# A change to a kernel

A Trainium2 kernel in Tile. Each change is traced through the code before it is run; then its result is given, and at the end why.

## The inputs

The reference program's inputs, by name, type and shape:

~~~text
L0_attn_x: float32 [16, 256, 128]
L0_attn_Wq: float32 [128, 128]
L0_attn_bq: float32 [128]
L0_attn_Wk: float32 [128, 32]
L0_attn_bk: float32 [32]
L0_attn_Wv: float32 [128, 32]
L0_attn_bv: float32 [32]
L0_attn_Wo: float32 [128, 128]
L0_attn_bo: float32 [128]
L0_attn_g1: float32 [128]
L0_attn_b1: float32 [128]
L0_attn_Wf1: float32 [128, 512]
L0_attn_bf1: float32 [512]
L0_attn_Wf2: float32 [512, 128]
L0_attn_bf2: float32 [128]
L0_attn_g2: float32 [128]
L0_attn_b2: float32 [128]
L0_ffn_gate_w: float32 [8, 128]
L0_ffn_w1: float32 [8, 448, 128]
L0_ffn_w2: float32 [8, 128, 448]
L0_ffn_w3: float32 [8, 448, 128]
~~~

## The kernel

This version passes the check below.

~~~python
from contextlib import ExitStack, contextmanager
import numpy as np
import concourse.bass as bass
import concourse.tile as tile
from concourse import mybir
from concourse._compat import with_exitstack
from concourse.bass import ts
from concourse.masks import make_identity
F32 = mybir.dt.float32
BF16 = mybir.dt.bfloat16
F16 = mybir.dt.float16
I32 = mybir.dt.int32
AF = mybir.ActivationFunctionType
ALU = mybir.AluOpType
AX = mybir.AxisListType
B, T, D = 16, 256, 128
H, KVH, HD = 16, 4, 8
GRP = H // KVH
WIN = 32
DFF = 512
E, F = 8, 448
EPS = 1e-5
JITTER2 = 0.02
NEG = -(2.0**100)
BELOW_ALL = -3e38
P = 128
R = 2
NB = B // R
BT = R * T // P
NU = 2
UT = NB // NU * BT
SB = T // WIN
GD = KVH * HD
KEYS = 2 * WIN
NFC = 4
FT = F - 3 * P
NDF = DFF // P
NTOK = B * T
TT = NTOK // P
TOP = 2
NSLOT = TOP * TT + E - 1
SG = 4
ROW = D + 2
WEXP = 2 * F + NFC * D
WQ, WK, WKS, WV = 0, 256, 320, 384
NW = 416
COLS = ["g1", "b1", "g2", "b2"]
def _packs(*groups):
    out = []
    for g in groups:
        parts, c0 = {}, 0
        for name, *shape in g:
            parts[name] = (c0, shape)
            c0 += int(np.prod(shape))
        out.append({"parts": parts, "width": c0})
    return out
PACKS = _packs(
    [
        ("gate", 32), ("cols", len(COLS)), ("first", E), ("lower", P), ("tile_start", NSLOT),
        ("keep", E * UT), ("spare", NSLOT), ("lanes", P), ("numbers", TT),
    ],
    [("wall", NW), ("tabq", T), ("cosk", T), ("sink", T), ("qbias", 7), ("kmask", 2 * KVH)],
    [("oh", P), ("mk", 6 * P)],
    [("wo", GRP, D), ("bo", D), ("bf2", D), ("wf1", DFF), ("bf1", NDF), ("wf2", NDF, D)],
)
@with_exitstack
def attn_moe_kernel(ctx: ExitStack, tc: tile.TileContext, a: dict, out: bass.AP):
    nc = tc.nc
    const = ctx.enter_context(tc.tile_pool(name="const", bufs=1))
    sb = ctx.enter_context(tc.tile_pool(name="sb", bufs=2))
    sm = ctx.enter_context(tc.tile_pool(name="sm", bufs=3))
    dram = ctx.enter_context(tc.tile_pool(name="dram", bufs=1, space=bass.MemoryType.DRAM))
    pa = ctx.enter_context(tc.tile_pool(name="pa", bufs=5, space=bass.MemoryType.PSUM))
    ph = ctx.enter_context(tc.tile_pool(name="ph", bufs=2, space=bass.MemoryType.PSUM))
    py = ctx.enter_context(tc.tile_pool(name="py", bufs=1, space=bass.MemoryType.PSUM))
    def bc(ap, axis, n):
        shape = list(ap.shape)
        shape.insert(axis, n)
        return ap.unsqueeze(axis).to_broadcast(shape)
    def bank(name):
        return pa.tile([P, 512], F32, tag="pa", name=name)
    def half(r):
        return slice(64 * r, 64 * r + 64)
    def quarter(r):
        return slice(32 * r, 32 * r + 32)
    x_blk = a["x"].rearrange("b t d -> (b t) d").rearrange("(n c p) d -> n p c d", c=BT, p=P)
    out_blk = out[0:NTOK].rearrange("(n c p) d -> n p c d", c=BT, p=P)
    packs = {}
    def pack(k, where):
        t = where.tile(
            [P, PACKS[k]["width"]], F32, tag="pr" if where is sb else f"pack{k}", name=f"pack{k}",
            bufs=3 if where is sb else 1,
        )
        nc.sync.dma_start(t, a[f"pack{k}"])
        for name, (c0, shape) in PACKS[k]["parts"].items():
            v = t[:, c0 : c0 + int(np.prod(shape))]
            if len(shape) == 2:
                v = v.rearrange("p (a b) -> p a b", b=shape[1])
            packs[name] = v
    xs = [sb.tile([P, BT, D], F32, tag="x", name=f"x_{n}", bufs=NB) for n in range(NB)]
    for n in range(NB):
        nc.sync.dma_start(xs[n], x_blk[n])
        if n == 1:
            pack(0, const)
    pack(1, const)
    pack(2, sb)
    pack(3, const)
    gate, cols, first, lower = (packs[k] for k in ("gate", "cols", "first", "lower"))
    tile_start, keep, spare = (packs[k] for k in ("tile_start", "keep", "spare"))
    numbers = packs["numbers"]
    wall, tabq, cosk, sink = (packs[k] for k in ("wall", "tabq", "cosk", "sink"))
    qbias, kmask = packs["qbias"], packs["kmask"]
    wo, bo, bf2 = packs["wo"], packs["bo"], packs["bf2"]
    wf1, bf1, wf2 = packs["wf1"], packs["bf1"], packs["wf2"]
    ident = const.tile([P, P], F32, tag="ident", name="ident")
    make_identity(nc, ident)
    ones = const.tile([P, P], F32, tag="ones", name="ones")
    nc.vector.memset(ones, 1.0)
    eps = const.tile([P, 2], F32, tag="eps", name="eps")
    nc.vector.memset(eps[:, 0:1], EPS)
    nc.vector.memset(eps[:, 1:2], EPS * EPS)
    power = const.tile([P, BT], F32, tag="power", name="power")
    nc.vector.memset(power, -0.5)
    def col(name):
        k = COLS.index(name)
        return cols[:, k : k + 1]
    table = dram.tile([NTOK, ROW], F32, tag="table", name="table")
    adds = [
        nc.sync.dma_start(
            out.rearrange("(c p) d -> p c d", p=P), bc(bf2, 1, TT + 1)
        )
    ]
    def add(i):
        tc.add_manual_dep(
            i.ins, adds[-1].ins.name,
            mybir.DependencyInfo(mybir.DependencyClass.Sync, mybir.DependencyReason.DATA),
            reason="they may share rows",
        )
        adds.append(i)
    def stats(src, n, name):
        st = sm.tile([P, n, 6], F32, tag=f"ln_st{n}", name=f"st_{name}")
        mv = sm.tile([P, n, 2], F32, tag=f"ln_mv{n}", name=f"mv_{name}")
        for t in range(n):
            nc.vector.bn_stats(st[:, t, :], src(t))
        for t in range(n):
            nc.vector.bn_aggr(mv[:, t, :], st[:, t, :])
        return mv
    def small(n, tag, name):
        return sm.tile([P, n], F32, tag=f"ln_{tag}{n}", name=f"{tag}_{name}")
    def behind(*found):
        stack = ExitStack()
        for i in found:
            stack.enter_context(tc.issue_after(i))
        return stack
    @contextmanager
    def in_order():
        traced = nc.cur_bb.bb.instructions
        ahead = traced[-1]
        yield
        start = next(k for k in reversed(range(len(traced))) if traced[k] is ahead) + 1
        for i in traced[start:]:
            e = i.engine
            if e not in (mybir.EngineType.PE, mybir.EngineType.DVE, mybir.EngineType.Activation):
                continue
            if e in ends:
                tc.add_manual_dep(
                    i, ends[e].name,
                    mybir.DependencyInfo(
                        mybir.DependencyClass.NoSync, mybir.DependencyReason.DATA
                    ),
                    reason="in_order",
                )
            ends[e] = i
    ends = {}
    def normed(dst, src, scale, shift, name):
        rows = sb.tile([P, BT, D], F32, tag="rows", name=f"rows_{name}", bufs=4)
        for t in range(BT):
            nc.scalar.activation(
                rows[:, t, :], src(t), AF.Identity,
                bias=shift[:, t : t + 1], scale=scale[:, t : t + 1],
            )
        yield
        pt = bank(f"pt_{name}")
        for t in range(BT):
            nc.tensor.transpose(pt[:, ts(t, P)], rows[:, t, :], ident)
        nc.scalar.copy(dst, pt)
    sg = const.tile([P, TT], F32, tag="sg", name="sg")
    counts = const.tile([P, NU, E], F32, tag="counts", name="counts")
    hots = const.tile([P, TOP, TT, E], F32, tag="hots", name="hots")
    places = const.tile([P, TT, E], F32, tag="places", name="places")
    number_of = const.tile([P, TT], F16, tag="number_of", name="number_of")
    found_at = {}
    nT = [None] * NB
    xns, norm, routed = {}, {}, {}
    def tokens(n):
        return lambda t: xs[n][:, t, :]
    def moments(u):
        n = UT
        st = sm.tile([P, n, 6], F32, tag="st_all", name=f"st_{u}", bufs=2)
        for t in range(n):
            nc.vector.bn_stats(st[:, t, :], xs[(u * UT + t) // BT][:, t % BT, :])
            if t == BT - 1:
                yield
        m2 = sm.tile([P, n], F32, tag="m2", name=f"m2_{u}", bufs=2)
        dv = sm.tile([P, 2, n], F32, tag="dv", name=f"dv_{u}", bufs=2)
        d, v = dv[:, 0], dv[:, 1]
        nc.vector.tensor_tensor(d, st[:, :, 1], st[:, :, 4], ALU.subtract)
        nc.vector.tensor_tensor(v, st[:, :, 2], st[:, :, 5], ALU.add)
        nc.vector.tensor_tensor(d, d, d, ALU.mult)
        nc.vector.scalar_tensor_tensor(v, d, D / 4.0, v, ALU.mult, ALU.add)
        roots = sm.tile([P, 2, n], F32, tag="roots", name=f"roots_{u}", bufs=2)
        nc.scalar.activation(roots[:, 0], v, AF.Sqrt, bias=eps[:, 0:1], scale=1.0 / D)
        nc.scalar.activation(roots[:, 1], v, AF.Sqrt, bias=eps[:, 1:2], scale=(1.0 + EPS) / D)
        nc.vector.tensor_tensor(m2, st[:, :, 1], st[:, :, 4], ALU.add)
        yield
        r = const.tile([P, 2, n], F32, tag=f"r{u}", name=f"r_{u}")
        nc.vector.reciprocal(r, roots)
        sh = const.tile([P, 2, n], F32, tag=f"sh{u}", name=f"sh_{u}")
        nc.vector.scalar_tensor_tensor(sh, bc(m2, 1, 2), -0.5, r, ALU.mult, ALU.mult)
        norm[u] = r, sh
        yield
        nc.vector.tensor_tensor(sg[:, ts(u, n)], roots[:, 1], r[:, 0], ALU.mult)
    def norm_on(eng, dst, src, scale, shift):
        if eng is nc.scalar:
            nc.scalar.activation(dst, src, AF.Identity, bias=shift, scale=scale)
        else:
            eng.tensor_scalar(dst, src, scale, shift, ALU.mult, ALU.add)
    def rows_in(u, some, eng):
        r, sh = norm[u]
        if u not in xns:
            xns[u] = sb.tile([P, UT, ROW], F32, tag="xn", name=f"xn_{u}", bufs=NU)
        for t in some:
            norm_on(
                eng, xns[u][:, t, 0:D], xs[(u * UT + t) // BT][:, t % BT, :],
                r[:, 0, t : t + 1], sh[:, 0, t : t + 1],
            )
    def turn(n, engines):
        u, k = divmod(n, NB // NU)
        r, sh = norm[u]
        rows = sb.tile([P, BT, D], F32, tag="rows", name=f"rows_n{n}", bufs=4)
        for t in range(BT):
            c = BT * k + t
            norm_on(
                engines[t], rows[:, t, :], xs[n][:, t, :], r[:, 1, c : c + 1], sh[:, 1, c : c + 1]
            )
        yield
        pt = bank(f"pt_n{n}")
        for t in range(BT):
            nc.tensor.transpose(pt[:, ts(t, P)], rows[:, t, :], ident)
        nT[n] = sb.tile([P, BT * P], F32, tag="nT", name=f"nT_{n}", bufs=NB)
        nc.scalar.copy(nT[n], pt)
        yield
        if k == 0:
            routed[u] = bank(f"pgt_{u}")
        nc.tensor.matmul(routed[u][quarter(k), :], lhsT=gate, rhs=nT[n], start=True, stop=True)
    def by_token(u):
        g = sb.tile([P, BT * P], F32, tag="gT", name=f"g_{u}", bufs=5)
        nc.scalar.copy(g, routed[u])
        pg = ph.tile([P, BT, NB // NU, 32], F32, tag="ph", name=f"pg_{u}")
        for t in range(BT):
            nc.tensor.transpose(pg[:, t].rearrange("p k e -> p (k e)"), g[:, ts(t, P)], ident)
        routed[u] = pg
    def tmp(shape, tag, name, dt=F32):
        return sm.tile([P, *shape], dt, tag=f"r_{tag}", name=f"{tag}_{name}", bufs=NU)
    def route(u):
        pg = routed.pop(u)
        s, dif, ex, fac = (
            v[:, k] for v in (
                sb.tile([P, 2, TOP, UT, E], F32, tag="pT", name=f"{name}_{u}", bufs=6)
                for name in ("s", "ex")
            ) for k in range(2)
        )
        few = sb.tile([P, 4, UT * E], F32, tag="pT", name=f"few_{u}", bufs=6)
        key, mag = (few[:, k].rearrange("p (t e) -> p t e", e=E) for k in (0, 1))
        both, cum = (few[:, k].rearrange("p (e t) -> p e t", t=UT) for k in (2, 3))
        nc.vector.tensor_tensor(
            s[:, 0].rearrange("p (k t) e -> p k t e", t=BT),
            pg.rearrange("p t k e -> p k t e")[:, :, :, 0:E],
            bc(sg[:, ts(u, UT)].rearrange("p (k t) -> p k t", t=BT), 3, E), ALU.mult,
        )
        top = tmp([TOP, UT], "top", u)
        hot = hots[:, :, ts(u, UT), :]
        kmx = tmp([TOP, UT], "kmx", u)
        for c in range(TOP):
            nc.vector.tensor_reduce(top[:, c], s[:, c], AX.X, ALU.max)
            nc.vector.tensor_tensor(key, s[:, c], bc(top[:, c], 2, E), ALU.is_equal)
            nc.vector.tensor_tensor(key, key, bc(first, 1, UT), ALU.mult)
            nc.vector.tensor_reduce(kmx[:, c], key, AX.X, ALU.max)
            nc.vector.tensor_tensor(hot[:, c], key, bc(kmx[:, c], 2, E), ALU.is_equal)
            if c == 0:
                nc.vector.scalar_tensor_tensor(
                    s[:, 1], hot[:, 0], BELOW_ALL, s[:, 0], ALU.mult, ALU.add
                )
        nc.vector.tensor_tensor(
            both, hot[:, 0].rearrange("p t e -> p e t"), hot[:, 1].rearrange("p t e -> p e t"),
            ALU.add,
        )
        pp = ph.tile([P, 2, E * UT], F32, tag="ph", name=f"pplace_{u}")
        for k, w in ((0, lower), (1, ones)):
            nc.tensor.matmul(
                pp[:, k], lhsT=w, rhs=both.rearrange("p e t -> p (e t)"), start=True, stop=True
            )
        yield
        nc.gpsimd.tensor_tensor(dif, bc(top, 3, E), s, ALU.subtract)
        nc.scalar.activation(ex, dif, AF.Exp, scale=-1.0)
        yield
        flat = cum.rearrange("p e t -> p (e t)")
        nc.vector.tensor_tensor_scan(flat, keep, pp[:, 1], 0.0, ALU.mult, ALU.add)
        nc.vector.tensor_copy(counts[:, u], cum[:, :, UT - 1])
        nc.vector.tensor_tensor(flat, flat, pp[:, 1], ALU.subtract)
        if u:
            nc.vector.tensor_tensor(cum, cum, bc(counts[:, 0], 2, UT), ALU.add)
        nc.vector.tensor_tensor(
            places[:, ts(u, UT), :].rearrange("p t e -> p e t"), cum,
            pp[:, 0].rearrange("p (e t) -> p e t", t=UT), ALU.add,
        )
        big = sb.tile([P, TOP, UT, E], F32, tag="rope", name=f"big_{u}", bufs=3)
        nc.vector.tensor_tensor(big, hot, bc(places[:, ts(u, UT), :], 1, TOP), ALU.mult)
        at_f = tmp([TOP, UT], "at_f", u)
        nc.vector.tensor_reduce(at_f, big, AX.X, ALU.add)
        at_i = tmp([2, TOP, UT], "at_i", u, I32)
        nc.vector.tensor_copy(at_i[:, 0], at_f)
        nc.vector.tensor_scalar(at_i[:, 1], at_i[:, 0], P - 1, None, ALU.bitwise_and)
        nc.vector.tensor_scalar(at_i[:, 0], at_i[:, 0], 7, None, ALU.logical_shift_right)
        at = const.tile([P, 2, TOP, UT], F16, tag=f"at{u}", name=f"at_{u}")
        nc.vector.tensor_copy(at, at_i)
        found_at[u] = at
        yield
        nc.vector.scalar_tensor_tensor(mag, s[:, 0], -1.0, s[:, 0], ALU.mult, ALU.max)
        nc.vector.tensor_tensor(fac, bc(mag, 1, TOP), bc(top, 3, E), ALU.max)
        nc.vector.scalar_tensor_tensor(fac, fac, JITTER2, dif, ALU.mult, ALU.is_ge)
        nc.gpsimd.tensor_tensor(ex, ex, fac, ALU.mult)
        yield
        gw = tmp([TOP, UT], "gw", u)
        nc.vector.tensor_reduce(gw, ex, AX.X, ALU.add)
        nc.vector.tensor_scalar(gw, gw, 2.0, None, ALU.mult)
        nc.vector.reciprocal(gw, gw)
        xn = xns[u]
        nc.vector.tensor_copy(xn[:, :, D], gw[:, 1])
        nc.vector.tensor_tensor(xn[:, :, D + 1], gw[:, 0], gw[:, 1], ALU.subtract)
        nc.sync.dma_start(table[ts(u, UT * P), :].rearrange("(t p) d -> p t d", p=P), xn)
    own = const.tile([P, NSLOT], I32, tag="own", name="own")
    first_of = const.tile([P, NSLOT], F32, tag="first_of", name="first_of")
    token = const.tile([P, NSLOT], I32, tag="token", name="token")
    row = const.tile([P, NSLOT], I32, tag="row", name="row")
    lane = {}
    ramp = sb.tile([P, P, UT], F16, tag="pr", name="ramp", bufs=3)
    def in_lanes(u):
        lane[u] = v = sb.tile([P, TOP, P, UT], F16, tag="pr", name=f"lane_{u}", bufs=3)
        for c in range(TOP):
            nc.vector.tensor_tensor(v[:, c], ramp, bc(found_at[u][:, 1, c], 1, P), ALU.is_equal)
    def slots():
        count = tmp([E], "count", 0, I32)
        whole = tmp([E], "whole", 0)
        nc.vector.tensor_tensor(whole, counts[:, 0], counts[:, 1], ALU.add)
        nc.vector.tensor_scalar(count, whole, float(P - 1), None, ALU.add)
        nc.vector.tensor_scalar(count, count, 7, None, ALU.logical_shift_right)
        nc.vector.tensor_copy(whole, count)
        end = tmp([E], "end", 0)
        nc.vector.tensor_tensor_scan(end, ones[:, 0:E], whole, 0.0, ALU.mult, ALU.add)
        base = tmp([E], "base", 0)
        nc.vector.tensor_tensor(base, end, whole, ALU.subtract)
        for u in range(NU):
            big = sb.tile([P, TOP, UT, E], F32, tag="rope", name=f"base_{u}", bufs=3)
            nc.vector.tensor_tensor(
                big, hots[:, :, ts(u, UT), :], bc(bc(base, 1, UT), 1, TOP), ALU.mult
            )
            at = tmp([TOP, UT], "tile", u)
            nc.vector.tensor_reduce(at, big, AX.X, ALU.add)
            nc.vector.tensor_tensor(found_at[u][:, 0], found_at[u][:, 0], at, ALU.add)
        yield
        found = py.tile([P, TOP, NSLOT], F32, tag="py", name="found")
        for c in range(TOP):
            for u in range(NU):
                v = sb.tile([P, NSLOT, UT], F16, tag="gT", name=f"tile_{u}_{c}", bufs=5)
                nc.vector.tensor_tensor(
                    v, ramp[:, 0:NSLOT], bc(found_at[u][:, 0, c], 1, NSLOT), ALU.is_equal
                )
                nc.vector.tensor_tensor(
                    v, v, bc(number_of[:, ts(u, UT)], 1, NSLOT), ALU.mult
                )
                for t in range(UT):
                    nc.tensor.matmul(
                        found[:, c], lhsT=lane[u][:, c, :, t], rhs=v[:, :, t],
                        start=(u == 0 and t == 0), stop=(u == NU - 1 and t == UT - 1),
                    )
        past = sb.tile([P, NSLOT, E], F32, tag="gT", name="past", bufs=5)
        nc.vector.tensor_tensor(past, bc(tile_start, 2, E), bc(end, 1, NSLOT), ALU.is_ge)
        own_f = tmp([NSLOT], "own_f", 0)
        nc.vector.tensor_reduce(own_f, past, AX.X, ALU.add)
        nc.vector.tensor_scalar(own, own_f, float(E - 1), None, ALU.min)
        tokens_of(found)
    def tokens_of(found):
        sum_f = tmp([NSLOT], "sum_f", 0)
        nc.vector.tensor_copy(sum_f, found[:, 1])
        nc.vector.tensor_tensor(sum_f, found[:, 0], sum_f, ALU.add)
        nc.vector.scalar_tensor_tensor(token, sum_f, 0.0, sum_f, ALU.is_gt, ALU.subtract)
        nc.vector.tensor_scalar(token, token, NTOK - 1, None, ALU.bitwise_and)
        empty = tmp([NSLOT], "empty", 0)
        nc.vector.scalar_tensor_tensor(empty, sum_f, 0.0, spare, ALU.is_equal, ALU.mult)
        nc.vector.tensor_tensor(row, token, empty, ALU.add)
        nc.vector.tensor_scalar(first_of, found[:, 0], 0.0, None, ALU.not_equal)
    def number(src, high, why):
        return nc.values_load(
            src, engines=[mybir.EngineType.SP], min_val=0, max_val=high,
            skip_runtime_bounds_check_because=why,
        )
    class Experts:
        def __init__(self):
            self.group, self.w, self.xT, self.th, self.it, self.ready = {}, {}, {}, {}, {}, []
            self.its = [
                const.tile([P, NFC, P], F32, tag=f"it{k}", name=f"it_{k}") for k in range(2)
            ]
            for it in self.its:
                nc.vector.memset(it[FT:P, 3], 0.0)
        def fetch(self, j):
            if j >= NSLOT:
                return
            g, c = divmod(j, SG)
            if c == 0:
                self.group[g] = sb.tile([P, SG, ROW], F32, tag="slx", name=f"slx_{g}", bufs=3)
            nc.gpsimd.indirect_dma_start(
                out=self.group[g][:, c, :],
                out_offset=None,
                in_=table[:, :],
                in_offset=bass.IndirectOffsetOnAxis(ap=token[:, j : j + 1], axis=0),
            )
        def notes(self, g):
            s = self.group[g]
            n = min(SG, NSLOT - g * SG)
            wt = sm.tile([P, SG], F32, tag="wt", name=f"wt_{g}")
            nc.vector.tensor_tensor(
                wt[:, 0:n], first_of[:, g * SG : g * SG + n], s[:, 0:n, D + 1], ALU.mult
            )
            nc.vector.tensor_tensor(wt[:, 0:n], wt[:, 0:n], s[:, 0:n, D], ALU.add)
            self.group[g] = s, wt
        def weights(self, j):
            e = number(own[0:1, j : j + 1], E - 1, "a count of at most E, with a minimum taken")
            w = sb.tile([P, WEXP], F32, tag="wexp", name=f"w_{j}", bufs=3)
            nc.sync.dma_start(w, a["wexp"][bass.ds(e, 1)].rearrange("o p f -> (o p) f"))
            self.w[j] = w
        def rows(self, j):
            px = py.tile([P, P], F32, tag="py", name=f"pxs_{j}")
            nc.tensor.transpose(px, self.group[j // SG][0][:, j % SG, 0:D], ident)
            xT = sb.tile([P, P], F32, tag="slxT", name=f"slxT_{j}")
            nc.scalar.copy(xT, px)
            self.xT[j] = xT
        def up(self, j, k):
            n = NFC - k
            p1 = ph.tile([P, n, P], F32, tag="ph", name=f"p{k}_{j}")
            for c in range(n):
                nc.tensor.matmul(
                    p1[:, c, :], lhsT=self.w[j][:, ts(NFC * k + c, P)], rhs=self.xT[j],
                    start=True, stop=True,
                )
            if k == 0:
                th = sb.tile([P, NFC, P], F32, tag="th", name=f"th_{j}")
                nc.scalar.activation(th, p1, AF.Tanh, scale=0.5)
                self.last = nc.vector.scalar_tensor_tensor(th, th, 1.0, p1, ALU.add, ALU.mult)
                self.th[j] = th
                self.it[j] = it = self.its[j % len(self.its)]
                nc.vector.tensor_tensor(it[0:FT, 3], p1[FT:P, 3], th[0:FT, 3], ALU.mult)
            else:
                nc.vector.tensor_tensor(
                    self.it[j][:, 0:3], p1, self.th.pop(j)[:, 0:3], ALU.mult
                )
        def down(self, j):
            wt = self.group[j // SG][1]
            c0 = j % SG
            w, it = self.w.pop(j), self.it.pop(j)
            yp = py.tile([P, D], F32, tag="py", name=f"yp_{j}")
            for c in range(NFC):
                nc.tensor.matmul(
                    yp, lhsT=it[:, c, :], rhs=w[:, 2 * F + c * D : 2 * F + (c + 1) * D],
                    start=(c == 0), stop=(c == NFC - 1),
                )
            y = sb.tile([P, D], F32, tag="sly", name=f"sly_{j}", bufs=4)
            nc.scalar.mul(y, yp, wt[:, c0 : c0 + 1])
            self.ready.append((j, y))
        def send(self):
            if not self.ready:
                return
            j, y = self.ready.pop(0)
            add(
                nc.gpsimd.indirect_dma_start(
                    out=out[:, :],
                    out_offset=bass.IndirectOffsetOnAxis(ap=row[:, j : j + 1], axis=0),
                    in_=y,
                    in_offset=None,
                    compute_op=ALU.add,
                )
            )
        def begin(self):
            for j in range(3):
                self.weights(j)
            for j in range(2 * SG):
                self.fetch(j)
        def stream(self):
            self.notes(0)
            self.rows(0)
            for j in range(NSLOT):
                g = j // SG
                self.send()
                self.fetch(j + 2 * SG)
                if j % SG == SG - 2 and (g + 1) * SG < NSLOT:
                    with tc.issue_after(self.last.ins):
                        self.notes(g + 1)
                self.up(j, 0)
                if j + 1 < NSLOT:
                    self.rows(j + 1)
                self.up(j, 1)
                if j:
                    self.down(j - 1)
                if 0 < j and j + 2 < NSLOT:
                    self.weights(j + 2)
                yield
            self.down(NSLOT - 1)
            while self.ready:
                self.send()
            yield
    wallg = const.tile([P, NW], F32, tag="wallg", name="wallg")
    bias = const.tile([P, 7], F32, tag="bias", name="bias")
    bo2 = const.tile([P, 2, D], F32, tag="bo2", name="bo2")
    wf1g = const.tile([P, DFF], F32, tag="wf1g", name="wf1g")
    bf1g = const.tile([P, NDF], F32, tag="bf1g", name="bf1g")
    ohb = const.tile([P, P], BF16, tag="ohb", name="ohb")
    mkb = const.tile([P, 6 * P], BF16, tag="mkb", name="mkb")
    def fold():
        nc.vector.tensor_scalar(wallg, wall, col("g1"), None, ALU.mult)
        nc.vector.tensor_copy(ohb, packs["oh"])
        nc.vector.tensor_copy(mkb, packs["mk"])
        yield
        pb = bank("pbias")
        for k in range(6):
            for r in range(R):
                nc.tensor.matmul(
                    pb[half(r), k : k + 1], lhsT=wall[:, 64 * k : 64 * k + 64], rhs=col("b1"),
                    start=True, stop=True,
                )
        nc.tensor.matmul(
            pb[0:GD, 6:7], lhsT=wall[:, WV : WV + GD], rhs=col("b1"), start=True, stop=True
        )
        yield
        nc.vector.tensor_tensor(bias[:, 0:6], pb[:, 0:6], qbias[:, 0:6], ALU.add)
        nc.vector.tensor_tensor(bias[0:GD, 6:7], pb[0:GD, 6:7], qbias[0:GD, 6:7], ALU.add)
        yield
        bvr = sb.tile([GD, P], F32, tag="bvr", name="bvr", bufs=1)
        nc.vector.tensor_scalar(bvr, ones[0:GD, :], bias[0:GD, 6:7], None, ALU.mult)
        po = bank("pbo")
        for j in range(GRP):
            nc.tensor.matmul(
                po[:, 0:D], lhsT=bvr, rhs=wo[0:GD, j, :], start=(j == 0), stop=(j == GRP - 1)
            )
        nc.vector.tensor_tensor(bo2, bc(po[:, 0:D], 1, 2), bc(bo, 1, 2), ALU.add)
        nc.vector.tensor_scalar(wf1g, wf1, col("g2"), None, ALU.mult)
        pf = bank("pbf")
        for c in range(NDF):
            nc.tensor.matmul(
                pf[:, c : c + 1], lhsT=wf1[:, ts(c, P)], rhs=col("b2"), start=True, stop=True
            )
        nc.vector.tensor_tensor(bf1g, pf[:, 0:NDF], bf1, ALU.add)
    last = {}
    class Block:
        def __init__(self, n):
            self.n = n
            self.pr, self.rz, self.pT = {}, {}, {}
        def seq(self, r):
            return nT[self.n][:, ts(r, T)]
        def scores(self, i2):
            ps = [bank(f"ps_{self.n}_{i2}_{r}") for r in range(R)]
            for r in range(R):
                nc.tensor.matmul(
                    ps[r], lhsT=ohb[half(r), :], rhs=mkb[half(r), 256 * (i2 > 0) :][:, 0:512],
                    start=True, stop=False,
                )
            for s in range(2):
                i = 2 * i2 + s
                c0 = 0 if i else P
                for r in range(R):
                    last["PE"] = nc.tensor.matmul(
                        ps[r][:, 2 * P * s + c0 : 2 * P * (s + 1)],
                        lhsT=self.qb[half(r), i].rearrange("p j q -> p (j q)"),
                        rhs=self.kb[half(r), max(i - 1, 0) : i + 1].rearrange("p c g k -> p (c g k)"),
                        start=False, stop=(s == 1),
                    )
            self.ps = getattr(self, "ps", {})
            self.ps[i2] = ps
        def weights(self, i2):
            for r, ps in enumerate(self.ps.pop(i2)):
                if i2 == 0:
                    self.pr[r] = sb.tile(
                        [P, SB, 2, KVH, WIN], F32, tag="pr", name=f"pr_{self.n}_{r}", bufs=3
                    )
                v = ps.rearrange("p (s c g k) -> p s c g k", s=2, c=2, g=KVH)
                mx = sm.tile([P, 2, KVH], F32, tag="mx", name=f"mx_{self.n}_{i2}_{r}")
                nc.vector.tensor_reduce(mx, v.rearrange("p s c g k -> p s g c k"), AX.XY, ALU.max)
                to = self.pr[r][:, 2 * i2 : 2 * i2 + 2]
                for s in range(2):
                    last["DVE"] = nc.vector.tensor_tensor(
                        to[:, s], v[:, s], bc(bc(mx[:, s], 1, 2), 3, WIN), ALU.subtract
                    )
                last["ACT"] = nc.scalar.activation(to, to, AF.Exp)
        def divide(self, r, h, eng):
            v = self.pr[r][:, 4 * h : 4 * h + 4]
            z = sm.tile([P, 4, KVH], F32, tag="z", name=f"z_{self.n}_{r}_{h}")
            nc.vector.tensor_reduce(z, v.rearrange("p i c g k -> p i g c k"), AX.XY, ALU.add)
            nc.vector.reciprocal(z, z)
            for i in range(4):
                eng.tensor_tensor(v[:, i], v[:, i], bc(bc(z[:, i], 1, 2), 3, WIN), ALU.mult)
        def turned(self, r, i2, eng):
            pp = bank(f"ppt_{self.n}_{r}_{i2}")
            for s in range(2):
                for c in range(2):
                    nc.tensor.transpose(
                        pp[:, ts(2 * s + c, P)],
                        self.pr[r][:, 2 * i2 + s, c].rearrange("p g k -> p (g k)"), ident,
                    )
            t = sb.tile([P, 2, 2, P], F32, tag="pT", name=f"pT_{self.n}_{r}_{i2}", bufs=6)
            v = pp.rearrange("p (s c q) -> p s c q", s=2, c=2)
            if eng is nc.scalar:
                nc.scalar.copy(t, v)
            else:
                nc.vector.tensor_copy(t, v)
            self.pT[r, i2] = t
        def values(self, h):
            po = bank(f"po_{self.n}_{h}")
            todo = [(i, c) for i in range(4 * h, 4 * h + 4) for c in (1, 0) if i - 1 + c >= 0]
            for k, (i, c) in enumerate(todo):
                for r in range(R):
                    nc.tensor.matmul(
                        po[quarter(r), ts(i - 4 * h, P)],
                        lhsT=self.vb[:, i - 1 + c, quarter(r)],
                        rhs=self.pT[r, i // 2][:, i % 2, c, :],
                        start=(k == 0), stop=(k == len(todo) - 1),
                    )
            nc.scalar.copy(
                self.oT[:, :, ts(h, P)].rearrange("p j (i q) -> p i j q", q=WIN),
                po[0 : R * GD].rearrange("p (i j q) -> p i j q", j=GRP, q=WIN),
            )
        def front(self):
            n = self.n
            pk, pv = bank(f"pk_{n}"), bank(f"pv_{n}")
            for c0, w0 in ((0, WK), (T, WKS)):
                for r in range(R):
                    nc.tensor.matmul(
                        pk[half(r), c0 : c0 + T], lhsT=wallg[:, w0 : w0 + 64], rhs=self.seq(r),
                        start=True, stop=True,
                    )
            for r in range(R):
                nc.tensor.matmul(
                    pv[quarter(r), 0:T], lhsT=wallg[:, WV : WV + GD], rhs=self.seq(r),
                    start=True, stop=True,
                )
            yield
            pq = []
            for j2 in range(GRP // 2):
                pq.append(bank(f"pq_{n}_{j2}"))
                for jj in range(2):
                    w0 = WQ + 64 * (2 * j2 + jj)
                    for r in range(R):
                        nc.tensor.matmul(
                            pq[j2][half(r), ts(jj, T)], lhsT=wallg[:, w0 : w0 + 64],
                            rhs=self.seq(r), start=True, stop=True,
                        )
                if j2 == (n == 0):
                    c = sb.tile([P, T], F32, tag="rope", name=f"kc_{n}", bufs=3)
                    nc.vector.scalar_tensor_tensor(
                        c, pk[:, 0:T], bias[:, 4:5], cosk, ALU.add, ALU.mult
                    )
                    s = sb.tile([P, T], F32, tag="rope", name=f"ks_{n}", bufs=3)
                    nc.vector.scalar_tensor_tensor(
                        s, pk[:, T : 2 * T], bias[:, 5:6], sink, ALU.add, ALU.mult
                    )
                    k = sb.tile([P, T], F32, tag="rope", name=f"k_{n}", bufs=3)
                    nc.vector.tensor_tensor(k, c, s, ALU.add)
                    self.kb = kb = sb.tile([P, SB, KVH, WIN], F32, tag="kb", name=f"kb_{n}")
                    for g in range(KVH):
                        nc.scalar.mul(
                            kb[:, :, g, :], k.rearrange("p (i k) -> p i k", k=WIN),
                            kmask[:, g : g + 1],
                        )
                    vd = sb.tile([R * GD, SB, KVH, WIN], F32, tag="vd", name=f"vd_{n}", bufs=1)
                    for g in range(KVH):
                        nc.scalar.mul(
                            vd[:, :, g, :],
                            pv[0 : R * GD, 0:T].rearrange("p (i k) -> p i k", k=WIN),
                            kmask[0 : R * GD, KVH + g : KVH + g + 1],
                        )
                yield
            self.qb = qb = sb.tile([P, SB, GRP, WIN], F32, tag="qb", name=f"qb_{n}")
            for j in range(GRP):
                nc.vector.scalar_tensor_tensor(
                    qb[:, :, j, :], pq[j // 2][:, ts(j % 2, T)].rearrange("p (i q) -> p i q", q=WIN),
                    bias[:, j : j + 1], tabq.rearrange("p (i q) -> p i q", q=WIN),
                    ALU.add, ALU.mult,
                )
            pt = bank(f"pvt_{n}")
            for i in range(SB):
                nc.tensor.transpose(
                    pt[:, ts(i, R * GD)], vd[:, i].rearrange("p g k -> p (g k)"),
                    ident[0 : R * GD, 0 : R * GD],
                )
            self.vb = sb.tile([P, SB, R * GD], F32, tag="vb", name=f"vb_{n}")
            nc.scalar.copy(self.vb, pt.rearrange("p (i c) -> p i c", c=R * GD))
            yield
            self.scores(0)
            yield
            for i2 in range(1, SB // 2):
                self.scores(i2)
                self.weights(i2 - 1)
                yield
                if i2 == 3:
                    for r in range(R):
                        self.divide(r, 0, nc.gpsimd)
            self.weights(SB // 2 - 1)
            yield
            for r in range(R):
                self.divide(r, 1, nc.vector)
            yield
        def back(self):
            n = self.n
            xb = xs[n]
            self.oT = sb.tile([R * GD, GRP, T], F32, tag="oT", name=f"oT_{n}", bufs=1)
            for h in range(2):
                for i2 in (2 * h, 2 * h + 1):
                    self.turned(0, i2, nc.scalar)
                    self.turned(1, i2, nc.scalar)
                    yield
                self.values(h)
                yield
            px = [bank(f"px_{n}_{r}") for r in range(R)]
            for r in range(R):
                nc.tensor.matmul(
                    px[r][:, 0 : 2 * D], lhsT=ones[32 * r : 32 * r + 1, :],
                    rhs=bo2[32 * r : 32 * r + 1].rearrange("p c d -> p (c d)"),
                    start=True, stop=False,
                )
            for h in range(2):
                for j in range(GRP):
                    for r in range(R):
                        nc.tensor.matmul(
                            px[r][:, ts(h, D)], lhsT=self.oT[quarter(r), j, ts(h, P)],
                            rhs=wo[quarter(r), j, :], start=False,
                            stop=(h == 1 and j == GRP - 1),
                        )
            x2 = sb.tile([P, BT, D], F32, tag="x2", name=f"x2_{n}")
            for r in range(R):
                t0 = BT * (n % (NB // NU)) + 2 * r
                nc.vector.tensor_tensor(
                    x2[:, 2 * r : 2 * r + 2, :],
                    px[r][:, 0 : 2 * D].rearrange("p (c d) -> p c d", d=D),
                    xns[n * NU // NB][:, t0 : t0 + 2, 0:D], ALU.add,
                )
            nc.gpsimd.tensor_tensor(xb, xb, x2, ALU.add)
            yield
            mv = stats(lambda t: x2[:, t, :], BT, f"c{n}")
            rs = small(BT, "rs", n)
            ve = small(BT, "ve", n)
            nc.vector.tensor_scalar(ve, mv[:, :, 1], EPS, None, ALU.add)
            nc.gpsimd.tensor_tensor(rs, ve, power, ALU.pow)
            yield
            sh = small(BT, "shc", n)
            nc.vector.scalar_tensor_tensor(sh, mv[:, :, 0], -1.0, rs, ALU.mult, ALU.mult)
            hT = sb.tile([P, BT * P], F32, tag="hT", name=f"hT_{n}", bufs=1)
            yield from normed(hT, lambda t: x2[:, t, :], rs, sh, f"f{n}")
            yield
            gT = []
            for c in range(NDF):
                pf = bank(f"pf_{n}_{c}")
                nc.tensor.matmul(pf, lhsT=wf1g[:, ts(c, P)], rhs=hT, start=True, stop=True)
                t = sb.tile([P, 512], F32, tag="gT", name=f"gT_{n}_{c}", bufs=5)
                nc.scalar.activation(t, pf, AF.Gelu, bias=bf1g[:, c : c + 1])
                gT.append(t)
            yield
            pf = bank(f"pff_{n}")
            for t in range(BT):
                for c in range(NDF):
                    nc.tensor.matmul(
                        pf[:, ts(t, D)], lhsT=gT[c][:, ts(t, P)], rhs=wf2[:, c, :],
                        start=(c == 0), stop=(c == NDF - 1),
                    )
            nc.vector.tensor_tensor(xb, pf.rearrange("p (c d) -> p c d", d=D), xb, ALU.add)
            done.append((state["step"], n))
            yield
    def finish(late):
        while done and done[0][0] + late <= state["step"]:
            n = done.pop(0)[1]
            add(nc.gpsimd.dma_start(out=out_blk[n], in_=xs[n], accum_op=ALU.add))
    BUSY, AHEAD, RATE = 48, 5, 2.45
    def attention():
        blocks = [Block(n) for n in range(NB)]
        for n in range(NB + 1):
            streams = []
            if n:
                streams.append(blocks[n - 1].back())
            if n < NB:
                streams.append(blocks[n].front())
            while streams:
                for g in list(streams):
                    if next(g, g) is g:
                        streams.remove(g)
                    else:
                        yield n
    att = attention()
    state = {"step": 0, "n": 0}
    done = []
    def go(k):
        for _ in range(k):
            if next(att, att) is att:
                return
            state["n"] += 1
    with tc.manual_schedule(engines={mybir.EngineType.SP, mybir.EngineType.Pool}):
        experts = Experts()
        routes = [route(u) for u in range(NU)]
        parts = [moments(u) for u in range(NU)]
        turns = []
        folds, finding = fold(), slots()
        act, dve, pool = nc.scalar, nc.vector, nc.gpsimd
        pool.tensor_copy(number_of, numbers)
        with in_order():
            busy = bank("busy")
            for _ in range(BUSY):
                nc.tensor.matmul(busy[:, 0:P], lhsT=ones, rhs=ones, start=True, stop=True)
            next(parts[0])
            next(parts[0])
            next(parts[1])
            next(parts[0])
            for n in range(NB + 2):
                if n < NB:
                    turns.append(
                        turn(n, (act, pool, pool, pool) if n < NB // NU else (dve, dve, pool, pool))
                    )
                    next(turns[n])
                if n == 1:
                    next(parts[1])
                    next(parts[1])
                    next(parts[0], None)
                    next(parts[1], None)
                if 1 <= n <= NB:
                    next(turns[n - 1])
                if n >= 2:
                    next(turns[n - 2], None)
                if n == NB // NU + 1:
                    by_token(0)
            by_token(1)
            next(routes[0])
            next(routes[0])
            pool.tensor_copy(ramp, bc(packs["lanes"], 2, UT))
            next(folds)
            next(routes[1])
            rows_in(0, range(0, 8), act)
            next(routes[1])
            rows_in(0, range(8, UT), act)
            rows_in(1, range(0, 8), act)
            next(folds)
            go(2)
            next(routes[0])
            next(routes[1])
            next(finding)
            next(routes[0])
            next(routes[1])
            rows_in(1, range(8, UT), pool)
            in_lanes(0)
            next(routes[0], None)
            next(routes[1], None)
            in_lanes(1)
            next(finding, None)
            next(folds)
        experts.begin()
        with behind(*ends.values()):
            go(AHEAD - 2)
            next(folds, None)
        steps = experts.stream()
        with behind(*(i.ins for i in last.values())):
            next(steps)
        for j, _ in enumerate(steps, 1):
            state["step"] = j
            finish(2)
            go(int((j + 1) * RATE) - int(j * RATE))
        go(1000)
        finish(0)
def _shape_constants():
    dims = HD // 2
    theta = (1.0 / 10000.0 ** (np.arange(dims, dtype=np.float32) / dims)).astype(np.float32)
    ang = np.outer(np.arange(T, dtype=np.float32), theta).astype(np.float32)
    p = np.arange(P)
    d = p % HD
    cos = np.cos(ang)[:, d % dims].T
    sin = np.sin(ang)[:, d % dims].T * np.where(d < dims, -1.0, 1.0)[:, None]
    plain = (p % 64 < GD)[:, None]
    scale = 1.0 / np.sqrt(np.float32(HD))
    group = (p % GD) // HD
    own = group[:, None] == np.arange(KVH)
    row = (p % 64)[:, None]
    key = np.arange(KEYS)[None, :]
    valid = (key <= row + WIN) & (key > row)
    def by_strip(v):
        v = np.where(v, 0.0, NEG).reshape(P, 2, 1, WIN)
        return np.broadcast_to(v, (P, 2, KVH, WIN)).reshape(P, -1) * (row < WIN)
    mk = [by_strip(valid & (key >= WIN)), by_strip(valid), by_strip(valid)]
    tok = np.arange(TT)[None, :] * P + p[:, None]
    c = {
        "tabq": np.where(plain, cos, sin),
        "cosk": cos,
        "sink": sin,
        "kmask": np.concatenate([own * scale, own], axis=1),
        "mk": np.concatenate(mk, axis=1),
        "oh": row == np.arange(P)[None, :] % WIN,
        "first": np.broadcast_to(E - np.arange(E), (P, E)),
        "lower": np.triu(np.ones((P, P)), 1),
        "tile_start": np.broadcast_to(np.arange(NSLOT), (P, NSLOT)),
        "keep": np.broadcast_to(np.tile(np.arange(UT) > 0, E), (P, E * UT)),
        "spare": np.broadcast_to(NTOK + p[:, None], (P, NSLOT)),
        "lanes": np.broadcast_to(p, (P, P)),
        "numbers": np.where(tok == 0, 1, np.where(tok <= NTOK // 2, -tok, NTOK + 1 - tok)),
    }
    return {k: np.ascontiguousarray(v, dtype=np.float32) for k, v in c.items()}
def _laid_out(i):
    def swap(w):
        return w.reshape(-1, w.shape[-1] // HD, 2, HD // 2)[:, :, ::-1].reshape(w.shape)
    def heads(w):
        both = np.stack([w, swap(w)], axis=1).reshape(-1, 2, KVH, GRP, HD)
        return both.transpose(0, 3, 1, 2, 4).reshape(-1, 2 * H * HD)
    def twice(w):
        return np.concatenate([w, w], axis=1)
    def rows(v):
        return np.tile(v.reshape(-1, 64).T, (R, 1))
    i = {k.split("_", 2)[2]: np.asarray(v) for k, v in i.items()}
    bq, bk, bv = i["bq"][None], i["bk"][None], i["bv"][None]
    wo = i["Wo"].reshape(KVH, GRP, HD, D).transpose(0, 2, 1, 3).reshape(GD, GRP, D)
    return {
        "x": i["x"],
        "gate": np.pad(i["gate_w"].T, ((0, 0), (0, 32 - E))),
        "wall": np.concatenate(
            [heads(i["Wq"]), twice(i["Wk"]), twice(swap(i["Wk"])), i["Wv"]], axis=1
        ),
        "cols": np.stack([i["g1"], i["b1"], i["g2"], i["b2"]], axis=1),
        "qbias": np.concatenate(
            [rows(heads(bq)), rows(twice(bk)), rows(twice(swap(bk))), rows(twice(bv))], axis=1
        ),
        "wo": np.tile(wo, (P // GD, 1, 1)),
        "bo": np.broadcast_to(i["bo"], (P, D)),
        "wf1": i["Wf1"],
        "bf1": i["bf1"].reshape(NDF, P).T,
        "wf2": i["Wf2"].reshape(NDF, P, D).transpose(1, 0, 2),
        "bf2": np.broadcast_to(i["bf2"], (P, D)),
        "wexp": np.concatenate(
            [
                i["w1"].transpose(0, 2, 1),
                np.roll(i["w3"].transpose(0, 2, 1), FT, axis=2),
                np.pad(i["w2"].transpose(0, 2, 1), ((0, 0), (0, NFC * P - F), (0, 0)))
                .reshape(E, NFC, P, D).transpose(0, 2, 1, 3).reshape(E, P, NFC * D),
            ],
            axis=2,
        ),
    }
def kernel(**inputs):
    import concourse.bacc as _bacc
    import concourse.tile as _tile
    from concourse.bass_utils import run_bass_kernel_spmd as _run
    nc = _bacc.Bacc("TRN2", target_bir_lowering=False, num_devices=1)
    arrays, args = {}, {}
    named = {**_laid_out(inputs), **_shape_constants()}
    for k, g in enumerate(PACKS):
        named[f"pack{k}"] = np.concatenate(
            [np.asarray(named.pop(n), np.float32).reshape(P, -1) for n in g["parts"]], axis=1
        )
    for name, v in named.items():
        v = np.ascontiguousarray(v)
        arrays[f"in_{name}_dram"] = v
        args[name] = nc.dram_tensor(
            f"in_{name}_dram", v.shape, mybir.dt.from_np(v.dtype), kind="ExternalInput"
        ).ap()
    out = nc.dram_tensor("out_0_dram", (NTOK + P, D), F32, kind="ExternalOutput").ap()
    with _tile.TileContext(nc) as tc:
        attn_moe_kernel(tc, args, out)
    r = _run(nc, [arrays], core_ids=[0])
    return r.results[0]["out_0_dram"][:NTOK].reshape(B, T, D)
~~~

## The check

Each version is built for the chip and then run in the instruction-level simulator with its race detector on. The run must end, and the outputs must be finite and agree with the reference within bounds. A version can fail by a data race, a semaphore race, a deadlock, NaN or inf, wrong values, a read of memory that it has not written, or a refusal by the build. The simulator fills memory that was never written with NaN and refuses most reads of bytes that still belong to an earlier tile. Tile gives a tile its slot at its first write; tiles of one tag take their slots in the order in which the code first writes them, while other ready work may be reordered; a deadlock over slots is found when the kernel is built. The race detector takes semaphore waits and drains, with what follows from them, as order. Queue order serves between TensorE's matmuls and transposes, except in the row-tile case below; on another engine it does not order a compute instruction's write after an earlier compute instruction's read, whatever the distance. It also counts as data races, when nothing orders them, two engines on one PSUM bank and 32-partition quadrant, reads included; two matmuls from different row tiles of one tiling mode into one bank and quadrant; and two Pool instructions in which different Q7 cores both read or both write the same 16 partitions, the cores being counted from each operand's start partition. A wait on an engine's compute instruction covers its earlier compute instructions. Most reads of SBUF or PSUM bytes last written under another tensor's name are refused, padding included.

## Change 1, to the kernel above

~~~diff
--- before.py
+++ after.py
@@ -175,9 +175,9 @@
     def normed(dst, src, scale, shift, name):
         rows = sb.tile([P, BT, D], F32, tag="rows", name=f"rows_{name}", bufs=4)
         for t in range(BT):
-            nc.scalar.activation(
-                rows[:, t, :], src(t), AF.Identity,
-                bias=shift[:, t : t + 1], scale=scale[:, t : t + 1],
+            norm_on(
+                nc.vector if t % 2 else nc.scalar, rows[:, t, :], src(t),
+                scale[:, t : t + 1], shift[:, t : t + 1],
             )
         yield
         pt = bank(f"pt_{name}")
@@ -520,7 +520,7 @@
             yield
     wallg = const.tile([P, NW], F32, tag="wallg", name="wallg")
     bias = const.tile([P, 7], F32, tag="bias", name="bias")
-    bo2 = const.tile([P, 2, D], F32, tag="bo2", name="bo2")
+    bo2 = const.tile([P, D], F32, tag="bo2", name="bo2")
     wf1g = const.tile([P, DFF], F32, tag="wf1g", name="wf1g")
     bf1g = const.tile([P, NDF], F32, tag="bf1g", name="bf1g")
     ohb = const.tile([P, P], BF16, tag="ohb", name="ohb")
@@ -551,7 +551,7 @@
             nc.tensor.matmul(
                 po[:, 0:D], lhsT=bvr, rhs=wo[0:GD, j, :], start=(j == 0), stop=(j == GRP - 1)
             )
-        nc.vector.tensor_tensor(bo2, bc(po[:, 0:D], 1, 2), bc(bo, 1, 2), ALU.add)
+        nc.vector.tensor_tensor(bo2, po[:, 0:D], bo, ALU.add)
         nc.vector.tensor_scalar(wf1g, wf1, col("g2"), None, ALU.mult)
         pf = bank("pbf")
         for c in range(NDF):
@@ -607,20 +607,16 @@
             nc.vector.reciprocal(z, z)
             for i in range(4):
                 eng.tensor_tensor(v[:, i], v[:, i], bc(bc(z[:, i], 1, 2), 3, WIN), ALU.mult)
-        def turned(self, r, i2, eng):
+        def turned(self, r, i2):
             pp = bank(f"ppt_{self.n}_{r}_{i2}")
-            for s in range(2):
-                for c in range(2):
-                    nc.tensor.transpose(
-                        pp[:, ts(2 * s + c, P)],
-                        self.pr[r][:, 2 * i2 + s, c].rearrange("p g k -> p (g k)"), ident,
-                    )
-            t = sb.tile([P, 2, 2, P], F32, tag="pT", name=f"pT_{self.n}_{r}_{i2}", bufs=6)
-            v = pp.rearrange("p (s c q) -> p s c q", s=2, c=2)
-            if eng is nc.scalar:
-                nc.scalar.copy(t, v)
-            else:
-                nc.vector.tensor_copy(t, v)
+            k0 = 0 if i2 else 1
+            for k in range(k0, 4):
+                nc.tensor.transpose(
+                    pp[:, ts(k, P)],
+                    self.pr[r][:, 2 * i2 + k // 2, k % 2].rearrange("p g k -> p (g k)"), ident,
+                )
+            t = sb.tile([P, 4, P], F32, tag="pT", name=f"pT_{self.n}_{r}_{i2}", bufs=6)
+            nc.scalar.copy(t[:, k0:], pp[:, P * k0 :].rearrange("p (k q) -> p k q", q=P))
             self.pT[r, i2] = t
         def values(self, h):
             po = bank(f"po_{self.n}_{h}")
@@ -630,7 +626,7 @@
                     nc.tensor.matmul(
                         po[quarter(r), ts(i - 4 * h, P)],
                         lhsT=self.vb[:, i - 1 + c, quarter(r)],
-                        rhs=self.pT[r, i // 2][:, i % 2, c, :],
+                        rhs=self.pT[r, i // 2][:, 2 * (i % 2) + c, :],
                         start=(k == 0), stop=(k == len(todo) - 1),
                     )
             nc.scalar.copy(
@@ -716,6 +712,9 @@
             yield
             for r in range(R):
                 self.divide(r, 1, nc.vector)
+            t0 = BT * (n % (NB // NU))
+            self.xn = xns[n * NU // NB][:, t0 : t0 + BT, 0:D]
+            nc.gpsimd.tensor_tensor(self.xn, self.xn, bc(bo2, 1, BT), ALU.add)
             yield
         def back(self):
             n = self.n
@@ -723,33 +722,26 @@
             self.oT = sb.tile([R * GD, GRP, T], F32, tag="oT", name=f"oT_{n}", bufs=1)
             for h in range(2):
                 for i2 in (2 * h, 2 * h + 1):
-                    self.turned(0, i2, nc.scalar)
-                    self.turned(1, i2, nc.scalar)
+                    self.turned(0, i2)
+                    self.turned(1, i2)
                     yield
                 self.values(h)
                 yield
             px = [bank(f"px_{n}_{r}") for r in range(R)]
-            for r in range(R):
-                nc.tensor.matmul(
-                    px[r][:, 0 : 2 * D], lhsT=ones[32 * r : 32 * r + 1, :],
-                    rhs=bo2[32 * r : 32 * r + 1].rearrange("p c d -> p (c d)"),
-                    start=True, stop=False,
-                )
             for h in range(2):
                 for j in range(GRP):
                     for r in range(R):
                         nc.tensor.matmul(
                             px[r][:, ts(h, D)], lhsT=self.oT[quarter(r), j, ts(h, P)],
-                            rhs=wo[quarter(r), j, :], start=False,
+                            rhs=wo[quarter(r), j, :], start=(h == 0 and j == 0),
                             stop=(h == 1 and j == GRP - 1),
                         )
             x2 = sb.tile([P, BT, D], F32, tag="x2", name=f"x2_{n}")
             for r in range(R):
-                t0 = BT * (n % (NB // NU)) + 2 * r
                 nc.vector.tensor_tensor(
                     x2[:, 2 * r : 2 * r + 2, :],
                     px[r][:, 0 : 2 * D].rearrange("p (c d) -> p c d", d=D),
-                    xns[n * NU // NB][:, t0 : t0 + 2, 0:D], ALU.add,
+                    self.xn[:, 2 * r : 2 * r + 2], ALU.add,
                 )
             nc.gpsimd.tensor_tensor(xb, xb, x2, ALU.add)
             yield
~~~

### Trace

1. The hunks, in order.
- `normed`: odd `t` goes to VectorE `tensor_scalar` through `norm_on`, even `t` stays on ScalarE. Touches `rows`, `x2`, `rs`, `sh`.
- `bo2` shrinks from `[P, 2, D]` to `[P, D]`.
- `fold`: `bo2 = po[:, 0:D] + bo`, without broadcasts.
- `turned`: for `i2 == 0` the transpose and copy of `k = 0` are dropped; the `pT` tile becomes `[P, 4, P]`.
- `values`: index `2 * (i % 2) + c` into `pT`.
- `front`: a new GpSimd in-place add of `bo2` into `xns[u][:, t0:t0+4, 0:D]`.
- `back`: the bias matmuls into `px[r]` go; `start=(h == 0 and j == 0)`; `x2` reads `self.xn`.

2. `normed`. Constants: `NB = 8`, `BT = 4`, `UT = 16`, `SB = 8`. `norm_on` is defined after `normed` in the same function, but `normed` first runs inside `back`, by which time the name is bound. VectorE computes `src * scale + shift` with two fp32 `[P, 1]` pointer scalars of one dtype, all in SBUF from partition 0. ScalarE computes `scale * in + bias`: the same formula. `sh` is written by VectorE just before and read by VectorE as a pointer scalar. The Trainium skill, "VectorE: DVE Perf Modes", warns that such a read is stale without a semaphore; Tile tracks the tile `shc` and emits that wait. The two engines write disjoint columns of `rows` in SBUF, so no bank rule applies.

3. `bo2`. One PSUM input (`po[:, 0:D]`, written on all 128 partitions because `bvr` is `[GD, P]`) and one SBUF input, both `[128, 128]`. Legal for VectorE, and every partition now holds the full bias row.

4. Is `bo2` written before its first read in trace order? `fold` has three yields; the `bo2` part runs on the fourth call. Calls: three `next(folds)` inside `in_order`, then `go(AHEAD - 2)`, then `next(folds, None)`. Steps of `front` for block 0: yield 1 after `pk`/`pv`, yields 2 and 3 in the `j2` loop, 4 after `vb`, 5 after `scores(0)`, 6 to 8 in the `i2` loop, 9 after `weights(3)`, 10 after the new add. `go(2)` and `go(3)` take five steps, so `bo2` is traced between steps 5 and 6, and the add at step 10 comes later.

5. The in-place add on `xns`. The question: does the bias reach `table`, which the experts gather from? `table` is written by the last line of `route`, `nc.sync.dma_start(table[...], xn)`, traced at `next(routes[0], None)` and `next(routes[1], None)` inside `in_order`. Counting for route 0: two calls early, a third before `next(finding)`, a fourth after it, the fifth reaches the DMA. `route` has four yields, so the fifth call does run it. The add is traced later, so Tile records a write after the DMA's read and makes GpSimd wait on its completion semaphore. `table` keeps the unbiased rows. The writers of `xns[u][:, :, 0:D]` are `rows_in`: (0, 0..8), (0, 8..16), (1, 0..8), (1, 8..16), all before. Ranges: block 0 gives `xns[0][:, 0:4]`, block 3 `xns[0][:, 12:16]`, block 4 `xns[1][:, 0:4]`, block 7 `xns[1][:, 12:16]`. Disjoint, so each token gets the bias once. The only later reader is `x2`, at rows `t0 + 2r .. t0 + 2r + 2`, the old index.

6. GpSimd legality and neighbours. All operands are SBUF, start at partition 0 and span 128, so each Q7 core keeps its own 16 partitions against the neighbouring Pool instructions (`divide`, `xb + x2`, `pow`). Pool is under `manual_schedule`, so its queue follows trace order. Can the add block on something that needs a later Pool instruction? It waits on the `table` DMA and on `bo2`. The gathers in `experts.begin()`, earlier in the Pool queue, already wait on that DMA. `bo2` needs VectorE and a `pa` slot for `pbo`. At that point the live `pa` tiles are `ps_0_0_0` and `ps_0_0_1`, with `pk`, `pv`, `pq`, `pvt` released by ScalarE, VectorE and TensorE readers: free slots out of 5 without Pool. The next slots go to `pbf` and the `ps` pairs as before. No cycle forms, and the `xn` tag has `bufs=NU`, so its use holds nobody.

7. `turned` and `values`. For `i2 = 0`, `k` runs 1, 2, 3: `k = 1` is `pr[:, 0, 1]`, `k = 2` is `pr[:, 1, 0]`, `k = 3` is `pr[:, 1, 1]`, into columns 128..512. The copy reads `pp[:, 128:]` and writes `t[:, 1:]`: only written columns. For `i2 = 3`, `k = 0..3` covers `pr[:, 6..7]`. Does `values` read `t[:, 0]` of `pT[r, 0]`? That needs `i = 0, c = 0`, and `todo` keeps only `i - 1 + c >= 0`; −1 is filtered out. For `h = 0` the indices are (0,1)→1, (1,1)→3, (1,0)→2, then `pT[r, 1]` 1, 0, 3, 2. They match `k = 2s + c`. Tile size stays 2048 bytes per partition.

8. `px` accumulation. Each `px[r]` is its own bank, so the row tiles `quarter(0)` and `quarter(1)` never share one. The Trainium skill, "PSUM — Partial Sum Buffer", states that a `first_mm` matmul clears the written-bits of the whole bank on the quadrants it writes, and that a matmul without it overwrites where the bit is clear. Here M = 128, all four quadrants. Trip `h=0, j=0`: clears the bank, writes columns 0..128. Trips `j=1..3` accumulate there. Trip `h=1, j=0`, `start=False`: columns 128..256 have clear bits, so it overwrites; `j=1..3` accumulate. No second `start` lands in the bank between. Columns 0..256 are fully written before VectorE reads `px[r][:, 0:2*D]`. This is the idiom that page lists as working for disjoint columns.

9. Waits lost with the removed bias matmuls: the wait on `bo2`, no longer needed on TensorE, and the wait for the slot's earlier readers. The slot wait passes to the new first write, `h=0, j=0`, which also waits on `oT`. The first writes keep the order `px_0`, `px_1`. `values(1)` has been traced before, so `po` needs no slot that `px` holds.

10. Values. Old: `x2 = (bo2 + attn·Wo) + xn`. New: `x2 = attn·Wo + (xn + bo2)`. Only the fp32 rounding order differs.

11. Weighing. No fault was found on the printed lines. The riskiest new access is the in-place GpSimd write into `xns`, which `table` must not see; it is closed by `nc.sync.dma_start(table[...], xn)` being traced earlier, so the add waits for that DMA. Next is the `start=False` write to columns 128..256 of `px`, closed by `start=(h == 0 and j == 0)` clearing the bank. The version is expected to pass.

Verdict before the run: it passes the check (chance of passing: 88 in 100).

### Result

The version passed the check. It also gave the right result on a Trainium2 chip.

## Why change 1 passed

A near version failed with a data race:

~~~text
PsumBankConflict: PSUM bank conflict (core 0): PE WRITE(px_0_0_1334) and the earlier PE WRITE(px_0_0_1334) both use PSUM bank 4, partitions 0-31, and nothing orders them: the earlier instruction is PE instruction #503 and engine PE is only synchronized with PE instructions through #499. PSUM collision: two Tensor Engine matmuls from different row tiles (stationary operands at SBUF partitions 0 and 64, tiling mode 32x128) write the same PSUM bank quadrant (partitions 0-127 and 0-127) without ordering. The PE array runs different row tiles of one tiling mode concurrently; on trn2 this is NRT error 1004 (PSUM_COLLISION) at 4 or more fp32 columns per matmul and silently wrong sums at 1-2 columns [cut]
~~~

From that version to this one (the hunks that bear on the fault; 2 others are left out):

~~~diff
--- before.py
+++ after.py
@@ -724,16 +728,11 @@
                 self.values(h)
                 yield
-            oT = sb.tile([P, GRP, P], F32, tag="oT", name=f"oT_{n}", bufs=1)
-            nc.scalar.copy(
-                oT.rearrange("p j (i q) -> p i j q", q=WIN),
-                self.po.rearrange("p (i j q) -> p i j q", j=GRP, q=WIN),
-            )
             px = [bank(f"px_{n}_{r}") for r in range(R)]
-            for j in range(GRP):
-                for h in range(2):
+            for h in range(2):
+                for j in range(GRP):
                     for r in range(R):
                         nc.tensor.matmul(
-                            px[r][:, ts(h, D)], lhsT=oT[quarter(2 * h + r), j, :],
-                            rhs=wo[quarter(2 * h + r), j, :], start=(h == 0 and j == 0),
+                            px[r][:, ts(h, D)], lhsT=self.oT[quarter(r), j, ts(h, P)],
+                            rhs=wo[quarter(r), j, :], start=(h == 0 and j == 0),
                             stop=(h == 1 and j == GRP - 1),
                         )
~~~

The place most open to breakage is the accumulation into `px[r]` in `back`. The rule is stated in the message and in the Trainium skill, "PSUM — Partial Sum Buffer", which agree: two matmuls from different row tiles of one tiling mode may not write one bank and quadrant unordered, and queue order does not separate them.

`lhsT=self.oT[quarter(r), j, ts(h, P)]` keeps this rule. The half `h` selects columns of `oT`, not partitions, so all 8 matmuls into `px[0]` have their stationary operand at partition 0, and all 8 into `px[1]` at partition 32, each in its own bank.

The near version used `lhsT=oT[quarter(2 * h + r), j, :]`. For `r = 0` this starts at partition 0 when `h = 0` and at 64 when `h = 1`, both writing 128 partitions of `px[0]`. That matches the message: `px_0_0_1334`, bank 4, stationary operands at 0 and 64. The pair is likely `j = 0`, `h = 0` and `h = 1`. Disjoint columns `ts(h, D)` do not help. Swapping the loop order alone would likely not help either (not run).

With the bias matmuls gone, `start=(h == 0 and j == 0)` clears the bank's written-bits once, so columns 128..256 are overwritten at their first matmul. The chip run gave the right result.

The trace in hindsight. Step 8 decided it: `px[r]` is one bank per row tile, and a single `start` serves both column halves. Step 11 did not list the row-tile rule among the risks, although the near version failed on it.

Step 6 is false in one phrase: "released by ScalarE, VectorE and TensorE readers". TensorE cannot read PSUM; `pk` and `pq` are read by VectorE, `pv` and `pvt` by ScalarE. Step 6 also rested on a guess, that `manual_schedule` keeps Pool in trace order; its definition is not printed.

The counts of steps 4, 5 and 7 hold on recount. The result settles the doubts over `table` receiving the bias and over a deadlock on Pool or `pa` slots.

To carry over. When a change edits matmuls whose stationary operand spans 32 or 64 partitions, list the operand's start partition for every matmul into each PSUM tile and check that one bank and quadrant sees one row tile among the matmuls of one tiling mode that no wait or drain orders. When a seeding matmul is removed, check that the first write to that bank and its quadrants now carries `start=True`, and that no other `start=True` falls there while an accumulation is open.
